# A change to a kernel

A Trainium2 kernel in raw Bass. Each change is traced through the code before it is run; then its result is given, and at the end why.

## The inputs

From the reference program:

~~~python
kernel_name = 'mk_vit_tower_cls_d1_tok_img4096_r4_869221'
~~~

The reference program's inputs, by name, type and shape:

~~~text
x: float32 [32, 128, 64, 2]
cls_tok: float32 [1, 1, 1024]
L0_tok_log_dt: float32 [128]
L0_tok_B: float32 [128, 64, 2]
L0_tok_inv_A_real: float32 [128, 64]
L0_tok_A_imag: float32 [128, 64]
L0_attn_Wq: float32 [1024, 1024]
L0_attn_Wk: float32 [256, 1024]
L0_attn_Wv: float32 [256, 1024]
L0_attn_Wo: float32 [1024, 1024]
L0_ffn_w: float32 [1024, 1024]
L0_ffn_b: float32 [1024]
~~~

## The kernel

This version passes the check below. Parts that the changes do not touch are left out, as marked.

~~~python
from contextlib import ExitStack
from dataclasses import dataclass
import math
from typing import Any
import numpy as np
import concourse.bass as bass
from concourse import mybir
F32 = mybir.dt.float32
F32R = mybir.dt.float32r
BF16 = mybir.dt.bfloat16
I32 = mybir.dt.int32
ALU = mybir.AluOpType
ACT = mybir.ActivationFunctionType
AX = mybir.AxisListType
P = 128
# ... lines 16 to 21 left out
HEADS, HKV, DH = 32, 8, 32
GQ = HEADS // HKV
HALVES = HEADS // 16
EC = L // P
# ... lines 26 to 28 left out
BK = 512
# ... lines 30 to 77 left out
def nth(tile):
    return number(tile) + 1
def fixed(tile):
    return isinstance(tile[0], int)
def at(tile, n):
    return fixed(tile) and number(tile) == n
# ... lines 84 to 89 left out
def at_least(eng, sem, value):
    if isinstance(value, int) and value <= 0:
        return
    eng.wait_ge(sem, value)
# ... lines 94 to 116 left out
W_PREP = (("w_raw", 36928, (4, L), F32), ("wq", 50496, (2, L), BF16))
ATTENTION = (
# ... lines 119 to 124 left out
    ("v_end", 46144, (KV,), F32), ("wq8", 46400, (EC, L), BF16),
# ... lines 126 to 179 left out
def mix_stage(nc, ctx, x, log_dt, B, inv_A, A_im, consts, h_dram, sbuf, psum, cst, ident_b, half_c, less_magic,
              rows_stored, products, rows_out, powers_ready, load_next):
    OUT_BANKS = 4
    S_DECAY, S_TURN = 2 * JB, 2 * JB + 1
    def sem(name):
        return ctx.enter_context(nc.semaphore("mix_" + name))
# ... lines 186 to 256 left out
    def gpsimd(pool):
# ... lines 258 to 261 left out
        def phase(k):
            at_least(pool, sin_done, k - 1)
# ... lines 264 to 285 left out
    def tensor(pe, between):
# ... lines 287 to 294 left out
        for kind, i in TURNS:
            if kind == "g":
                if i % (G_TURNS // 2) == 0:
                    pe.wait_ge(turn_in, 2 + 2 * i // G_TURNS)
                for q in range(4):
                    part, slot = divmod(4 * i + q, JB)
                    mm = nc.tensor.transpose(g_ps[:, part, slot, :],
                                             dup[:, 4 * i + q].rearrange("h n r -> h (n r)"), ident)
                mm.then_inc(turned, 1)
# ... lines 304 to 313 left out
            bank = ps[r % OUT_BANKS]
            if kind == "swap":
                hs = NH // XR
                mm = nc.tensor.matmul(bank[:], swap, c1[:, i * hs:(i + 1) * hs, :].rearrange("p h c -> p (h c)"),
                                      start=True, stop=True)
            elif kind == "x":
                for q in range(4):
                    mm = nc.tensor.transpose(bank[:, q * P:(q + 1) * P],
                                             xin[:, 4 * i + q].rearrange("h n r -> h (n r)"), ident)
            else:
                for q, slot in enumerate((S_DECAY, S_TURN)):
                    mm = nc.tensor.transpose(bank[:, q * P:(q + 1) * P],
                                             dup[:, slot].rearrange("h n r -> h (n r)"), ident)
            mm.then_inc(turned, 1)
        pe.wait_ge(turned_out, len(COPIED))
        for k in range(NCP):
            pe.wait_ge(powers_ready, k + 1)
            for half in range(2):
                if (k, half) != (0, 0):
                    pe.wait_ge(products, 2 * k + half + 1)
                for i in range(PAIRS):
                    if (k, half) == (0, 0):
                        pe.wait_ge(first_products, i + 1)
                    at_least(pe, rows_out, unit(k, half, i) - OUT_BANKS + 1)
                    bank = ps[i]
                    for e in range(2):
                        for jj in range(2):
# ... lines 341 to 343 left out
                            for term in (m1, m2):
                                mm = nc.tensor.matmul(bank[:, cols],
# ... lines 346 to 348 left out
                    mm.then_inc(rows_ready, 1)
                    if (k, half) == (NCP - 1, 1):
                        between(i)
    def scalar(act, between, load_last_rows):
        def copy_round(r):
            kind, i = COPIED[r]
            act.wait_ge(turned, TURNS.index((kind, i)) + 1)
            bank = ps[r % OUT_BANKS]
            if kind == "x":
                nc.scalar.copy(c1[:, :, 4 * i:4 * i + 4].rearrange("p h c -> p c h"),
                               bank[:].rearrange("p (c h) -> p c h", c=4)).then_inc(turned_out, 1)
            elif kind == "swap":
                hs = NH // XR
                nc.scalar.copy(c2[:, i * hs:(i + 1) * hs, :].rearrange("p h c -> p (h c)"),
                               bank[:]).then_inc(turned_out, 1)
            else:
                nc.scalar.copy(rates[:], bank[:, 0:2 * P].rearrange("p (q h) -> p q h", q=2)).then_inc(turned_out, 1)
        def magnitudes(k, h0, n):
            if h0 == 0:
                at_least(act, rows_ready, 2 * PAIRS * (k - 2))
# ... lines 369 to 373 left out
        def sine(k):
            act.wait_ge(fracs, k + 1)
            at_least(act, powers_ready, k)
# ... lines 377 to 398 left out
        for k in range(NCP):
            for half in range(2):
                if k >= 1:
                    act.wait_ge(rows_stored[half], 16 * JB // 2 * k)
                for i in range(PAIRS):
                    act.wait_ge(rows_ready, unit(k, half, i + 1))
                    nc.scalar.copy(ho[:, half, 2 * i:2 * i + 2, :],
# ... lines 406 to 414 left out
    def vector(v):
# ... lines 416 to 425 left out
        def whole(k):
            v.wait_ge(phases, k + 1)
            at_least(v, fracs, k)
# ... lines 429 to 500 left out
        def coefficients(k, half):
            at_least(v, rows_ready, unit(k - 1, half, PAIRS))
# ... lines 503 to 523 left out
        V.tensor_copy(ident_b[:], ident).then_inc(products, 1)
# ... lines 525 to 534 left out
def attention_stage(nc, ctx, cls, h_dram, p_dram, ctx_dram, tail_dram, ml_dram, v0_dram, scale_dram, sbuf, psum, small_sb, cst,
                    ident_b, half_c, less_magic, h_stored, products, rows_out, powers_ready, raw_in, load_w, shared):
# ... lines 537 to 540 left out
    def sem(name):
        return ctx.enter_context(nc.semaphore("att_" + name))
# ... lines 543 to 546 left out
    cls_sb, w_raw, wq, wq8 = sbuf["cls_sb"], sbuf["w_raw"], sbuf["wq"], sbuf["wq8"]
    xT_hi, xT_lo, hbuf, xn, sm = sbuf["xT_hi"], sbuf["xT_lo"], sbuf["hbuf"], sbuf["xn"], sbuf["sm"]
    qT, kT, v_sb, pr, pT, ctxo = sbuf["qT"], sbuf["kT"], sbuf["v_sb"], sbuf["pr"], sbuf["pT"], sbuf["ctxo"]
    ra, rb, rsq, rsk, c_end = sbuf["ra"], sbuf["rb"], sbuf["rsq"], sbuf["rsk"], sbuf["c_end"]
    q_end, k_end, v_end = sbuf["q_end"], sbuf["k_end"], sbuf["v_end"]
    pB, v_new = sbuf["pB"], sbuf["v_new"]
    ml, ri, st, mv, ve, rstd, gate, wmax, wsc, winv = small_sb
    ps = [psum[f"att_ps{i}"] for i in range(8)]
    S_BANK = ps[0:4]
    C_BANK = ps[4]
    Y_BANK = ps[5]
    PROJ = [ps[6], ps[7]]
    h_loaded = [sem(f"h_loaded{i}") for i in range(2)]
    h_end_in = sem("h_end_in")
    v0_out = shared["v0_out"]
    cls_in = sem("cls_in")
    cls_stats = sem("cls_stats")
    cls_var_ready = sem("cls_var_ready")
    cls_rstd_ready = sem("cls_rstd_ready")
    cls_xn_ready = sem("cls_xn_ready")
    turned = sem("turned")
    hi_done = sem("hi_done")
    lo_done = sem("lo_done")
    ROUNDS = [("w", i) for i in range(EC)] + [("x", i) for i in range(XROUNDS)] + \
             [("w", i) for i in range(EC, NBLK * EC)]
    R_MIX, R_ALL = EC, len(ROUNDS)
    R_RAW1 = 2 * EC + XROUNDS
    w_in = [sem(f"w_in{i}") for i in range(2)]
    wmax_ready = sem("wmax_ready")
    w_scaled = sem("w_scaled")
# ... lines 577 to 584 stand in the diff
    var_ready = sem("var_ready")
    rstd_ready = sem("rstd_ready")
    xn_ready = sem("xn_ready")
    x_turned = sem("x_turned")
    x_hi = sem("x_hi")
    x_lo = sem("x_lo")
    projected = sem("projected")
    v_stored = shared["v_stored"]
    rot_ready = sem("rot_ready")
    rope_ready = shared["rope_ready"]
    k_turned = sem("k_turned")
    k_stored = sem("k_stored")
    q_turned = sem("q_turned")
    q_stored = sem("q_stored")
    scored = sem("scored")
    masked = shared["masked"]
    negmax_ready = sem("negmax_ready")
    exp_done = sem("exp_done")
    inverse_ready = sem("inverse_ready")
    p_ready = sem("p_ready")
    p_turned = shared["p_turned"]
    p_parted = shared["p_parted"]
    p_whole = [sem(f"p_whole{i}") for i in range(HALVES)]
    no_keys = sem("no_keys")
    c_end_zero = sem("c_end_zero")
    v_moved = sem("v_moved")
    weighed = shared["weighed"]
    ctx_ready = shared["ctx_ready"]
    ctx_saved = shared["ctx_saved"]
    ctx_stored = shared["ctx_stored"]
    ml_stored = shared["ml_stored"]
    rest_out = shared["rest_out"]
    def group_at(t, s, lag):
        return (shifted(t, -1), s - lag) if s >= lag else (shifted(t, -2), s - lag + STEPS)
    def rounds_at(t, s):
        if at(t, -2):
            return {0: range(8, 12), 2: range(12, 14), 5: range(14, 16), 7: range(16, 18)}.get(s, ())
        if at(t, -1) and s < 4:
            return range(18 + 2 * s, 20 + 2 * s)
        return ()
    def x_bank(n, r):
        return C_BANK if r == 1 and fixed(n) and nth(n) <= 2 else Y_BANK
    def heads_of(g):
        return slice(16 * (g // 4) + g % 4, 16 * (g // 4) + 16, 4)
    def w_round_at(t, s):
        if at(t, -1):
            return {5: 0}.get(s)
        if at(t, 0):
            return {0: 1, 3: 2, 5: 3}.get(s)
        return None
    def w_quantise_at(t, s):
        if at(t, -1):
            return {7: (0, 1)}.get(s, ())
# ... lines 638 to 654 stand in the diff
        body((0, 0))
        body((0, 1))
        body((1, 0))
        body((1, 1))
        with eng.Fori(2, NB // 2 - 1) as m:
            body((m, 0))
            body((m, 1))
        body((NB // 2 - 1, 0))
        body((NB // 2 - 1, 1))
        body((NB // 2, 0))
        body((NB // 2, 1))
    def load_cls(sp):
        sp.dma_start(cls_sb[:], cls.rearrange("a b e -> (a b) e").to_broadcast([P, L])).then_inc(cls_in, 16)
    def load_last_rows(eng, rows, parts):
        eng.wait_ge(rows_out, 8 * NCP)
        for j in parts:
            cols = L // GQ
            eng.dma_start(hbuf[0:NB, 1, j * cols:(j + 1) * cols], rows[NB * j:NB * j + NB]).then_inc(h_end_in, 16)
    def load(eng, t):
        if not at(t, 0):
            eng.wait_ge(xn_ready, XROUNDS * (nth(t) - 1))
        eng.dma_start(hbuf[:, t[1], :], h_dram[bass.ds(number(t), 1)].rearrange("a t e -> (a t) e")
                      ).then_inc(h_loaded[t[1]], 16)
    def sync(sp, load_scales):
        def store(b, half):
            sp.wait_ge(ctx_ready, 2 * number(b) + half + 1)
            sp.dma_start(ctx_dram[bass.ds(number(b), 1), :, half * BK:(half + 1) * BK]
                         .rearrange("a t e -> (a t) e"), ctxo[:, half, :]).then_inc(ctx_stored[half], 16)
        def store_ml(b):
            sp.wait_ge(exp_done, STEPS * number(b) + STEPS)
            sp.dma_start(ml_dram[bass.ds(number(b), 1)], ml[P - 1:P, b[1]].rearrange("p s h -> p (s h)")
                         ).then_inc(ml_stored[b[1]], 16)
        def load_w_pair(i):
            if i < 2:
                sp.wait_ge(turned, R_RAW1)
# ... lines 690 to 695 stand in the diff
                sp.dma_start(p_dram[:, DH * k:DH * (k + 1), q, :].rearrange("g k f -> k g f"),
                             c_end[DH * k:DH * (k + 1)]).then_inc(no_keys, 16)
        def part_p(b, g):
            sp.wait_ge(p_turned, STEPS * number(b) + g + 1)
            for q in range(4):
                keys = min(q + 2, 4)
                sp.dma_start(p_dram[g].rearrange("(k d) q f -> q d k f", k=4)[q, :, 0:keys],
                             pB[DH * q:DH * (q + 1), g % 2, 0:keys].rearrange("d k h f -> d k (h f)")
                             ).then_inc(p_parted[g % 2], 16)
        def whole_p(b, g):
            if at(b, 0) and g == 0:
                sp.wait_ge(quantised, EC)
                sp.wait_ge(no_keys, 48)
            sp.wait_ge(p_parted[g % 2], 256 * number(b) + 64 * (g // 2) + 64)
            sp.dma_start(pT[:, g // 4, g % 4, :], p_dram[g].rearrange("k q f -> k (q f)")
                         ).then_inc(p_whole[g // 4], 16)
        def body(t):
            c = shifted(t, -2)
            if exists(shifted(t, 2), NB) and fixed(t) and number(t) <= 0:
                load(sp, shifted(t, 2))
            if at(t, -2):
                load_w_pair(0)
                load_w_pair(1)
                sp.dma_start(h_dram[NB, NB:P], cls.rearrange("a b e -> (a b) e").to_broadcast([P - NB, L])
# ... lines 720 to 729 stand in the diff
                if s == 4 and exists(c, NB):
                    store(c, 0)
                d, g = group_at(t, s, 4)
                if exists(d, NB):
                    part_p(d, g)
                d, g = group_at(t, s, 5)
                if exists(d, NB):
                    whole_p(d, g)
                if s == 1 and exists(c, NB):
                    store_ml(c)
                if s == 7 and exists(c, NB):
                    store(c, 1)
            if at(t, NB):
                load_scales(sp)
        for half in range(2):
            sp.wait_ge(h_stored[half], 16 * JB // 2 * NCP)
        iterations(sp, body)
    def gpsimd(pool):
        G = nc.gpsimd
        def inverse_deviation(b):
            pool.wait_ge(var_ready, nth(b) + 1)
            G.tensor_tensor(rstd[:], ve[:], half_c[:], ALU.pow).then_inc(rstd_ready, 1)
        def rope_sum(t, blk):
            cols = KV if blk == 0 else BK
            rows = slice(0, NB if last_rows(t) else P)
            pool.wait_ge(rot_ready, NBLK * nth(t) + blk + 1)
            if last_rows(t):
                dst = k_end[rows] if blk == 0 else q_end[rows, (blk - 1) * BK:blk * BK]
            elif blk == 0:
                at_least(pool, k_turned, number(t))
                dst = rsk[:]
            else:
                at_least(pool, q_turned, 2 * number(t) + blk - 1)
# ... lines 763 to 775 left out
        def save_ctx(b, half):
            pool.wait_ge(ctx_ready, 2 * number(b) + half + 1)
            G.tensor_copy(c_end[:, GQ * half:GQ * half + GQ, bass.ds(number(b), 1)],
                          ctxo[:, half, :].rearrange("p (q k) -> p q k", q=GQ)[:, :, P - 1:P]
                          ).then_inc(ctx_saved, 1)
        def body(t):
# ... lines 782 to 785 left out
            for s in range(STEPS):
                if s == 2 and exists(b, NB):
                    pool.wait_ge(v_stored, nth(b) + 1)
                    if not fixed(b) or number(b) >= 2:
                        pool.wait_ge(weighed, 2 * (number(b) - 1))
                        pool.wait_ge(v0_out, 16)
                if s == 3 and has_rows(n) and not last_rows(n):
                    pool.wait_ge(rstd_ready, nth(n) + 1)
                    pool.wait_ge(x_turned, 2 * nth(n))
# ... lines 795 to 818 left out
    def pe_round(pe, r):
# ... lines 820 to 824 left out
        if r >= 4:
            pe.wait_ge(hi_done, r - 3)
            pe.wait_ge(lo_done, r - 3)
# ... lines 828 to 831 left out
        bank = ps[r % 4 + (4 if r < R_MIX else 0)]
        for q in range(4):
            src = xn[:, (4 * i + q) * P:(4 * i + q + 1) * P] if kind == "x" else \
                raw[i // EC][:, q, (i % EC) * P:(i % EC + 1) * P]
            mm = nc.tensor.transpose(bank[:, q * P:(q + 1) * P], src, ident)
        mm.then_inc(turned, 1)
    def tensor(pe, turn_wo, project_first):
        PARTS = ((xT_hi, w_hi), (xT_hi, w_lo), (xT_lo, w_hi))
        def project(t, n0, n1):
            for n in range(n0, n1):
                blk, r = divmod(n, EC * 3)
                e, part = divmod(r, 3)
                q = NBLK * nth(t) + blk
                bank = PROJ[(t[1] + blk) % 2]
                if r == 0:
                    at_least(pe, rot_ready, q - 1)
                    if blk == 2:
                        pe.wait_ge(v_stored, nth(t) + 1)
                    if last_rows(t):
                        done = EC * (blk + 1) + (XROUNDS if blk > 0 else 0)
                        pe.wait_ge(hi_done, done)
                        pe.wait_ge(lo_done, done)
                if blk == 0 and r in (0, EC * 3 // 2):
                    half = r // (EC * 3 // 2)
                    pe.wait_ge(x_hi, 2 * nth(t) + half + 1)
                    pe.wait_ge(x_lo, 2 * nth(t) + half + 1)
                x_part, w_part = PARTS[part]
                tok = 0 if blk == 0 and not last_rows(t) else 1
                mm = nc.tensor.matmul(bank[:], x_part[:, t[1], e, tok:tok + P], w_part[blk][:, e, :],
                                      start=(r == 0), stop=(r == EC * 3 - 1))
                if r == EC * 3 - 1:
                    mm.then_inc(projected, 1)
        def turn_k(t):
            u = number(t)
            pe.wait_ge(rope_ready, NBLK * nth(t) + 1)
            at_least(pe, q_stored, 2 * u)
            pe.wait_ge(x_lo, 2 * nth(t) + 2)
            for a in range(HALVES):
                mm = nc.tensor.transpose(Y_BANK[:, a * P:(a + 1) * P], rsk[:, a * P:(a + 1) * P], ident)
            mm.then_inc(k_turned, 1)
        def turn_q(b, half):
            u = number(b)
            pe.wait_ge(rope_ready, NBLK * nth(b) + 2 + half)
            if half == 0:
                pe.wait_ge(k_stored, u + 1)
                if exists(shifted(b, 1), NB):
                    pe.wait_ge(x_lo, 2 * nth(b) + 4)
            else:
                pe.wait_ge(q_stored, 2 * u + 1)
            for q in range(GQ):
                mm = nc.tensor.transpose(Y_BANK[:, q * P:(q + 1) * P], rsq[:, q * P:(q + 1) * P], ident)
            mm.then_inc(q_turned, 1)
        def turn_x(n, r):
            pe.wait_ge(xn_ready, XROUNDS * nth(n) + r + 1)
            at_least(pe, x_lo, 2 * nth(n) + (r if x_bank(n, r) is Y_BANK else 0))
            at_least(pe, k_stored, number(n))
            for q in range(4):
# ... lines 889 to 914 stand in the diff
                    mm = nc.tensor.matmul(S_BANK[j][:, q * P:(q + 1) * P], qT[rows, half, q, :],
                                          kT[rows, b[1], half, :], start=True, stop=True)
# ... lines 917 to 924 stand in the diff
            for j in range(4):
                g = 4 * half + j
                for q in range(GQ):
                    mm = nc.tensor.matmul(C_BANK[DH * q:DH * (q + 1), j * P:(j + 1) * P],
                                          v_sb[:, b[1], g * DH:(g + 1) * DH],
                                          pT[:, half, j, :].rearrange("p (a h f) -> p h a f", a=4, h=GQ)[:, q],
                                          start=True, stop=True)
            mm.then_inc(weighed, 1)
        def body(t):
            b, c, n = shifted(t, -1), shifted(t, -2), shifted(t, 1)
            per_step = NBLK * EC * 3 // STEPS
            ahead = 4
            for s in range(STEPS):
                if s % 4 == 1 and exists(b, NB):
                    scores(b, s // 4)
                if s == 5 and exists(t, NB):
                    turn_k(t)
                if has_rows(t):
                    project(t, s * per_step, s * per_step + ahead)
                if s == 0 and exists(b, NB):
                    turn_q(b, 0)
                if s == 3 and exists(b, NB):
                    turn_q(b, 1)
                if s == 3 and exists(c, NB):
                    weigh(c, 0)
                if s == 6 and has_rows(n):
                    turn_x(n, 0)
                if s == 7 and has_rows(n):
                    turn_x(n, 1)
                if s == 7 and exists(c, NB):
# ... lines 955 to 962 stand in the diff
                    if s == 0:
                        pe.wait_ge(rot_ready, NBLK * (NB + 1))
                    turn_wo(pe, 2 * s)
                    turn_wo(pe, 2 * s + 1)
                if at(t, NB + 1) and s > 0:
                    project_first(pe, s)
        iterations(pe, body)
    def act_round(act, r):
        kind, i = ROUNDS[r]
        if r == 0:
            act.wait_ge(products, 2 * NCP)
        act.wait_ge(turned, r + 1)
        bank = ps[r % 4 + (4 if r < R_MIX else 0)]
        if kind == "x":
            nc.scalar.copy(xT_hi[:, :, 4 * i:4 * i + 4, 0],
                           bank[:].rearrange("p (c k) -> p c k", c=4)[:, :, 0].unsqueeze(1)
                           .to_broadcast([P, 2, 4])).then_inc(hi_done, 1)
        else:
            nc.scalar.copy(w_hi[i // EC][:, i % EC, :], bank[:]).then_inc(hi_done, 1)
    def scalar(act, copy_wo, split_first, load_wo, load_first):
        def store_k(t):
            act.wait_ge(k_turned, number(t) + 1)
            nc.scalar.copy(kT[:, t[1]], Y_BANK[:, 0:HALVES * P].rearrange("p (a k) -> p a k", a=HALVES)
                           ).then_inc(k_stored, 1)
        def store_q(t, half):
            act.wait_ge(q_turned, 2 * number(t) + half + 1)
            nc.scalar.copy(qT[:, half], Y_BANK[:].rearrange("p (q k) -> p q k", q=GQ)).then_inc(q_stored, 1)
        def exponentials(b, g):
            n = STEPS * number(b) + g
            act.wait_ge(negmax_ready, n + 1)
            at_least(act, p_turned, n - 3)
            for q in range(GQ):
                h = 16 * (g // 4) + 4 * q + g % 4
                a = nc.scalar.activation(pr[:, g % 4, q, :], sm[:, g % 2, q, :], ACT.Exp,
                                         bias=ml[:, b[1], 0, h:h + 1], accum_out=ml[:, b[1], 1, h:h + 1])
            a.then_inc(exp_done, 1)
        def split_x(n, r):
            act.wait_ge(x_turned, 2 * nth(n) + r + 1)
            nc.scalar.copy(xT_hi[:, n[1], 4 * r:4 * r + 4, 1:WHOLE],
                           x_bank(n, r)[:].rearrange("p (c k) -> p c k", c=4)).then_inc(x_hi, 1)
        def store_v(t):
            bank = PROJ[t[1]]
            act.wait_ge(rot_ready, NBLK * nth(t) + 1)
            if last_rows(t):
                for half in range(2):
                    act.wait_ge(h_stored[half], 16 * JB // 2 * NCP)
                nc.scalar.copy(v_end[0:NB], bank[0:NB, KV:2 * KV]).then_inc(v_stored, 1)
                return
            at_least(act, v_moved, number(t))
            nc.scalar.copy(v_new[:], bank[:, KV:2 * KV]).then_inc(v_stored, 1)
        def context(b, half):
            u = 2 * number(b) + half
            act.wait_ge(weighed, u + 1)
            at_least(act, ctx_stored[half], 16 * number(b))
            at_least(act, ctx_saved, u - 1)
# ... lines 1018 to 1030 stand in the diff
                if wo_rounds_at(t, s):
                    copy_wo(act, wo_rounds_at(t, s)[0])
                    copy_wo(act, wo_rounds_at(t, s)[1])
                if s == 0 and exists(shifted(t, 2), NB) and not (fixed(t) and number(t) <= 0):
                    load(act, shifted(t, 2))
                if s == 4 and at(t, 2):
                    act.wait_ge(w_scaled, EC // 2)
                    with nc.allow_non_contiguous_dma(reason="1024 scales"):
                        act.dma_start(scale_dram.rearrange("a (t p) -> (a p) t", p=P), wsc[:]
                                      ).then_inc(scales_out, 16)
                if s == 0 and exists(b, NB):
                    store_q(b, 0)
                if s == 0 and at(t, NB):
                    act.wait_ge(projected, NBLK * (NB + 1))
                    load_first(act)
                    load_wo(act, (1,))
                    split_first(act)
                if s == 3 and exists(b, NB):
                    store_q(b, 1)
                if s == 3 and exists(c, NB):
                    context(c, 0)
                if s == 3 and at(t, NB - 1):
                    act.wait_ge(projected, NBLK * nth(t) + 1)
                    load_wo(act, (0,))
                if s == 4 and has_rows(t):
                    store_v(t)
                if s == 5 and exists(t, NB):
                    store_k(t)
                if s == 6 and has_rows(n):
                    split_x(n, 0)
                if s == 7 and has_rows(n):
                    split_x(n, 1)
                if s == 7 and exists(c, NB):
# ... lines 1064 to 1071 stand in the diff
                if exists(d, NB):
                    exponentials(d, g)
        iterations(act, body)
    def vector(v, lower_wo, split_first):
        V = nc.vector
        def lower_round(r):
            kind, i = ROUNDS[r]
            v.wait_ge(hi_done, r + 1)
            bank = ps[r % 4 + (4 if r < R_MIX else 0)]
            if kind == "x":
                V.tensor_tensor(xT_lo[:, :, 4 * i:4 * i + 4, 0],
                                bank[:].rearrange("p (c k) -> p c k", c=4)[:, :, 0].unsqueeze(1)
                                .to_broadcast([P, 2, 4]),
                                xT_hi[:, :, 4 * i:4 * i + 4, 0].bitcast(F32), ALU.subtract).then_inc(lo_done, 1)
            else:
                V.tensor_tensor(w_lo[i // EC][:, i % EC, :], bank[:], w_hi[i // EC][:, i % EC, :].bitcast(F32),
                                ALU.subtract).then_inc(lo_done, 1)
        def statistics(n):
            u = nth(n)
            if last_rows(n):
                v.wait_ge(h_end_in, 16 * GQ)
            else:
                v.wait_ge(h_loaded[n[1]], 16 * (n[0] + 1))
            rows = slice(0, NB if last_rows(n) else P)
            for q in range(2):
                V.bn_stats(st[rows, q, :], hbuf[rows, n[1], q * BK:(q + 1) * BK]).then_inc(stats, 1)
            v.wait_ge(stats, 2 * u + 2)
            V.memset(gate[:], 0.0)
# ... lines 1100 to 1110 left out
        def split_x(n, r):
            v.wait_ge(x_hi, 2 * nth(n) + r + 1)
            V.tensor_tensor(xT_lo[:, n[1], 4 * r:4 * r + 4, 1:WHOLE],
                            x_bank(n, r)[:].rearrange("p (c k) -> p c k", c=4),
                            xT_hi[:, n[1], 4 * r:4 * r + 4, 1:WHOLE].bitcast(F32), ALU.subtract
                            ).then_inc(x_lo, 1)
        def rotate(t, blk):
            n = NBLK * nth(t) + blk
            heads = HKV if blk == 0 else BK // DH
            cos, sin = (C_CK, C_SK) if blk == 0 else (C_CQ, C_SQ)
            rows = slice(0, P)
            if last_rows(t):
                cos, sin = (C_EK, C_EK + DH) if blk == 0 else (C_EQ, C_EQ + DH)
                rows = slice(0, NB)
            count = rows.stop
            bank = PROJ[(t[1] + blk) % 2][rows, 0:heads * DH].rearrange("p (h d) -> p h d", d=DH)
            a = ra[rows, 0:heads * DH].rearrange("p (h d) -> p h d", d=DH)
            b = rb[rows, 0:heads * DH].rearrange("p (h d) -> p h d", d=DH)
            hd = DH // 2
            v.wait_ge(projected, n + 1)
            at_least(v, rope_ready, n)
            V.tensor_tensor(a, bank, cst[rows, cos:cos + DH].unsqueeze(1).to_broadcast([count, heads, DH]),
                            ALU.mult)
            V.tensor_tensor(b[:, :, 0:hd], bank[:, :, hd:DH],
                            cst[rows, sin:sin + hd].unsqueeze(1).to_broadcast([count, heads, hd]), ALU.mult)
            V.tensor_tensor(b[:, :, hd:DH], bank[:, :, 0:hd],
                            cst[rows, sin + hd:sin + DH].unsqueeze(1).to_broadcast([count, heads, hd]),
                            ALU.mult).then_inc(rot_ready, 1)
        def part_turned(b, g):
            n = STEPS * number(b) + g
# ... lines 1141 to 1147 stand in the diff
            n = STEPS * number(b) + g
            v.wait_ge(scored, 2 * number(b) + g // 4 + 1)
            at_least(v, exp_done, n - 1)
            V.tensor_tensor(sm[:, g % 2], S_BANK[g % 4][:].rearrange("p (q k) -> p q k", q=GQ),
                            cst[:, C_MASK:C_MASK + P].unsqueeze(1).to_broadcast([P, GQ, P]),
                            ALU.add).then_inc(masked, 1)
        def row_maximum(b, g):
            n = STEPS * number(b) + g
            if g == 0 and (not fixed(b) or number(b) >= 2):
                v.wait_ge(ml_stored[b[1]], 16 * b[0])
            v.wait_ge(masked, n + 1)
            V.tensor_reduce(ml[:, b[1], 0, heads_of(g)], sm[:, g % 2], AX.X, ALU.max, negate=True
                            ).then_inc(negmax_ready, 1)
        def inverse(b, g):
            n = STEPS * number(b) + g
            v.wait_ge(exp_done, n + 1)
            at_least(v, p_ready, n - 1)
            V.reciprocal(ri[:, g % 2, :], ml[:, b[1], 1, heads_of(g)]).then_inc(inverse_ready, 1)
        def round_w(i):
            both = slice(2 * i, 2 * i + 2)
            v.wait_ge(w_in[i % 2], 16 * (i // 2 + 1))
            V.tensor_reduce(wmax[:, both], w_raw[:, 2 * (i % 2):2 * (i % 2) + 2, :], AX.X, ALU.max,
                            apply_absolute_value=True).then_inc(wmax_ready, 1)
            v.wait_ge(wmax_ready, i + 1)
            V.tensor_scalar(wsc[:, both], wmax[:, both], 1.0 / 127.0, 1e-8, ALU.mult, ALU.max).then_inc(w_scaled, 1)
            v.wait_ge(w_scaled, i + 1)
            V.reciprocal(winv[:, both], wsc[:, both]).then_inc(winv_ready, 1)
# ... lines 1175 to 1240 left out
def ffn_stage(nc, ctx, bias, h_dram, ctx_dram, tail_dram, v0_dram, scale_dram, ml_dram, out, sbuf, psum, cst, ident_b, half_c,
              small_sb, wo_in, shared, x_turned, scored, rope_ready, xn_ready):
# ... lines 1243 to 1246 left out
    def sem(name):
        return ctx.enter_context(nc.semaphore("ffn_" + name))
    wo_raw, wo_hi, wo_lo, wq8 = sbuf["wo_raw"], sbuf["wo_hi"], sbuf["wo_lo"], sbuf["wq8"]
# ... lines 1250 to 1258 left out
    C_BANK = [psum["ffn_c0"], psum["ffn_c1"]]
    Y_BANK = [psum["ffn_y0"], psum["ffn_y1"]]
    O_BANK = [psum["ffn_o0"], psum["ffn_o1"]]
# ... lines 1262 to 1296 left out
    weighed, masked, p_parted, p_turned = shared["weighed"], shared["masked"], shared["p_parted"], shared["p_turned"]
    ctx_ready = shared["ctx_ready"]
    ctx_stored, ctx_saved, ml_stored = shared["ctx_stored"], shared["ctx_saved"], shared["ml_stored"]
    rest_out, scales_out, v_stored = shared["rest_out"], shared["scales_out"], shared["v_stored"]
    v0_out = shared["v0_out"]
    def last_rows(t):
        return at(t, NB)
    def turned_ctx(n, r):
        return C_BANK[r][:] if last_rows(n) else ctx_in[:, n[1], r * BK:(r + 1) * BK]
# ... lines 1306 to 1336 left out
    def load_scales(sp):
        sp.wait_ge(rope_ready, NBLK * (NB + 1))
        sp.wait_ge(scales_out, 16)
# ... lines 1340 to 1342 left out
    def sync(sp):
# ... lines 1344 to 1356 left out
        def body(t):
# ... lines 1358 to 1370 left out
            if at(t, 2):
                sp.wait_ge(v0_out, 16)
                for q in range(GQ):
                    sp.dma_start(tail_dram[NB:P].rearrange("t (g q d) -> t g q d", g=HKV, q=GQ)[:, :, q, :],
                                 v0_dram.rearrange("o (g d) -> o g d", g=HKV).to_broadcast([P - NB, HKV, DH])
                                 ).then_inc(rest_out, 16)
            if at(t, 3):
                sp.wait_ge(end_ready, 1)
                sp.dma_start(tail_dram[0:NB], ctx_end[0:NB]).then_inc(rest_out, 16)
                sp.wait_ge(rest_out, 16 * (3 + GQ))
# ... lines 1381 to 1389 left out
    def gpsimd(pool):
        def body(t):
# ... lines 1392 to 1403 left out
            if exists(c, NT) and not last_rows(c):
                pool.wait_ge(biased, number(c) + 1)
                pool.wait_ge(scaled, 2 * number(c) + 2)
                at_least(pool, out_stored[c[1]], 16 * c[0])
# ... lines 1408 to 1411 left out
    def project(pe, t, n0, n1):
        u = number(t)
        for n in range(n0, n1):
# ... lines 1415 to 1419 left out
            if r == 0:
                at_least(pe, resid, 2 * u + half - 1)
            c_part, w_part = PARTS[part]
            mm = nc.tensor.matmul(O_BANK[half][:], c_part[:, t[1], e, :], w_part[:, e, half * BK:(half + 1) * BK],
                                  start=(r == 0), stop=(r == PER_HALF - 1))
            if r == PER_HALF - 1:
                mm.then_inc(out_proj, 1)
    def turn_wo(pe, r):
# ... lines 1428 to 1433 left out
        for q in range(4):
            mm = nc.tensor.transpose(O_BANK[r % 2][:, q * P:(q + 1) * P],
                                     wo_raw[:, 4 * b + q, f * P:(f + 1) * P], ident)
        mm.then_inc(wo_turned, 1)
# ... lines 1438 to 1443 left out
    def copy_wo(act, r):
        b, f = divmod(r, EC)
        act.wait_ge(wo_turned, r + 1)
        nc.scalar.copy(wo_hi[:, f, b * BK:(b + 1) * BK], O_BANK[r % 2][:]).then_inc(wo_hi_done, 1)
# ... lines 1448 to 1452 left out
    def upper_ctx(act, n):
# ... lines 1454 to 1457 left out
        for r in range(2):
            if last_rows(n):
                act.wait_ge(c_turned, r + 1)
            nc.scalar.copy(cT_hi[:, n[1], 4 * r:4 * r + 4, :].rearrange("p c k -> p (c k)"),
# ... lines 1462 to 1472 left out
    def tensor(pe):
        def turn_last_rows(n, r):
            pe.wait_ge(ctx_loaded[n[1]], 16 * (n[0] + 1))
            for q in range(4):
                mm = nc.tensor.transpose(C_BANK[r][:, q * P:(q + 1) * P],
                                         ctx_in[:, n[1], (4 * r + q) * P:(4 * r + q + 1) * P], ident)
            mm.then_inc(c_turned, 1)
        def turn_c_end():
            pe.wait_ge(ctx_saved, 2 * NB)
            for c in range(EC):
                mm = nc.tensor.transpose(C_BANK[c // 4][:, (c % 4) * P:(c % 4 + 1) * P], c_end[:, c, :], ident)
            mm.then_inc(c_end_turned, 1)
        def dense_layer(c, half):
            u = number(c)
            if half == 0:
                pe.wait_ge(xq_turned[c[1]], TURN_COUNT * (c[0] + 1))
            at_least(pe, scaled, 2 * u + half - 1)
            for e in range(EC):
                mm = nc.tensor.matmul(Y_BANK[half][:], xqT[:, c[1], e, :], wq8[:, e, half * BK:(half + 1) * BK],
                                      start=(e == 0), stop=(e == EC - 1))
            mm.then_inc(dense, 1)
        def body(t):
            c, n = shifted(t, -1), shifted(t, 1)
            if exists(t, NT) and not at(t, 0):
                project(pe, t, 0, 2 * PER_HALF)
            if last_rows(n):
                turn_last_rows(n, 0)
                turn_last_rows(n, 1)
            if exists(c, NT):
                dense_layer(c, 0)
                dense_layer(c, 1)
            if at(t, 2):
# ... lines 1505 to 1510 stand in the diff
            c, n = shifted(t, -1), shifted(t, 1)
            if exists(n, NT) and not last_rows(n):
                upper_ctx(act, n)
            if last_rows(n):
                upper_ctx(act, n)
            if at(t, 1):
                act.wait_ge(end_args, 1)
                nc.scalar.activation(e_end[0:NB], w_end[0:NB], ACT.Exp).then_inc(end_exp, 1)
        iterations(act, body)
    def vector(v):
        V = nc.vector
        def residual(t, half):
            u = number(t)
            cols = slice(half * BK, (half + 1) * BK)
            if half == 0:
                v.wait_ge(h_loaded[t[1]], 16 * (t[0] + 1))
                at_least(v, biased, u - 1)
            v.wait_ge(out_proj, 2 * u + half + 1)
            V.tensor_tensor(h1[:, t[1], cols], O_BANK[half][:], h_in[t[1]][:, cols], ALU.add).then_inc(resid, 1)
            v.wait_ge(resid, 2 * u + half + 1)
            V.bn_stats(st[:, half, :], h1[:, t[1], cols]).then_inc(stats, 1)
        def variance(t):
            u = number(t)
            v.wait_ge(stats, 2 * u + 2)
            V.memset(gate[:], 0.0)
            V.bn_aggr(mv[:], st[:].rearrange("p a b -> p (a b)")).then_inc(aggr, 1)
            v.wait_ge(aggr, u + 1)
# ... lines 1538 to 1556 left out
        def scale_out(c, half):
# ... lines 1558 to 1562 left out
            at_least(v, out_ready, u - 1)
# ... lines 1564 to 1606 left out
        def end_context():
            v.wait_ge(c_end_turned, 1)
            for a in range(HALVES):
                heads = slice(16 * a, 16 * a + 16)
                t = V.tensor_tensor(
                    ctx_end[R, a * BK:(a + 1) * BK].rearrange("p (j q d) -> p j q d", q=GQ, j=4),
                    C_BANK[a][R].rearrange("p (j q d) -> p j q d", q=GQ, j=4),
# ... lines 1614 to 1647 left out
def program(nc, x, cls_tok, log_dt, B, inv_A, A_im, Wq, Wk, Wv, Wo, w, bias, consts, out):
# ... lines 1649 to 1651 left out
    tail_dram = nc.dram_tensor("ctx_last_rows", (P, L), F32, kind="Internal").ap()
    ml_dram = nc.dram_tensor("softmax_last_rows", (NB, 2 * HEADS), F32, kind="Internal").ap()
    v0_dram = nc.dram_tensor("cls_value", (1, KV), F32, kind="Internal").ap()
    scale_dram = nc.dram_tensor("w_scales", (1, L), F32, kind="Internal").ap()
    with ExitStack() as ctx:
        sbuf = overlaid(nc, ctx, MIX, MIX_LOOP, WEIGHTS, RAW, W_PREP, ATTENTION, WO_RAW, FFN)
        psum = overlaid_banks(
            nc, ctx,
            [(f"mix_ps{i}", (BK,), F32) for i in range(4)] + [("mix_g", (2, JB, NH), F32)],
            [(f"att_ps{i}", (BK,), F32) for i in range(8)],
            [("ffn_c0", (BK,), F32), ("ffn_c1", (BK,), F32), ("ffn_y0", (BK,), F32), ("ffn_y1", (BK,), F32),
             ("ffn_xq", (2 * BK,), BF16), ("ffn_gap", (BK,), F32), ("ffn_o0", (BK,), F32), ("ffn_o1", (BK,), F32)])
        def sb(name, shape, dt=F32):
            return ctx.enter_context(nc.sbuf_tensor(name, [P] + list(shape), dt))
        def sem(name):
            return ctx.enter_context(nc.semaphore(name))
        cst = sb("cst", (C_KEEP,))
        ident_b = sb("ident_b", (P,), BF16)
        half_c = sb("half_c", (1,))
        less_magic = sb("less_magic", (1,))
        att_small = (sb("ml", (2, 2, HEADS)), sb("ri", (2, GQ)), sb("st", (2, 6)), sb("mv", (2,)), sb("ve", (1,)),
                     sb("rstd", (1,)), sb("gate", (1,)), sb("wmax", (EC,)), sb("wsc", (EC,)), sb("winv", (EC,)))
        ffn_small = (sb("ffn_st", (2, 6)), sb("ffn_mv", (2,)), sb("ffn_ve", (1,)), sb("ffn_rstd", (1,)),
                     sb("ffn_gate", (1,)), sb("xm", (1,)), sb("xs", (2, 1)), sb("xi", (1,)))
        raw_in = [sem(f"raw_in{i}") for i in range(NBLK)]
        wo_in = [sem(f"wo_in{i}") for i in range(2)]
        h_stored = [sem(f"h_stored{i}") for i in range(2)]
        products = sem("mix_products")
# ... lines 1680 to 1686 stand in the diff
        def load_qkv(sp):
            raw0 = sbuf["raw0"]
            sp.dma_start(raw0[:, 0:2, :], Wk.rearrange("(t p) e -> p t e", p=P)).then_inc(raw_in[0], 16)
            sp.dma_start(raw0[:, 2:4, :], Wv.rearrange("(t p) e -> p t e", p=P)).then_inc(raw_in[0], 16)
            for b in range(1, NBLK):
                for j in range(4):
                    sp.dma_start(sbuf[f"raw{b}"][DH * j:DH * (j + 1)],
                                 Wq[(b - 1) * BK + j * P:(b - 1) * BK + (j + 1) * P, :]
                                 .rearrange("(q d) e -> d q e", d=DH)).then_inc(raw_in[b], 16)
        def load_wo(sp, halves):
            for b in halves:
                sp.dma_start(sbuf["wo_raw"][:, 4 * b:4 * b + 4, :],
                             Wo[b * BK:(b + 1) * BK, :].rearrange("(t p) f -> p t f", p=P)).then_inc(wo_in[b], 16)
        def load_w(sp, rows, i):
            return sp.dma_start(rows, w[2 * i * P:2 * (i + 1) * P, :].rearrange("(t p) i -> p t i", p=P))
        mix = mix_stage(nc, ctx, x, log_dt, B, inv_A, A_im, consts, h_dram, sbuf, psum, cst, ident_b, half_c, less_magic,
                        h_stored, products, rows_out, powers_ready, load_qkv)
        att, turn_first, copy_first, load_cls, load_last_rows, x_turned, scored, rope_ready, xn_ready = attention_stage(
            nc, ctx, cls_tok, h_dram, p_dram, ctx_dram, tail_dram, ml_dram, v0_dram, scale_dram, sbuf, psum, att_small, cst,
            ident_b, half_c, less_magic, h_stored, products, rows_out, powers_ready, raw_in, load_w, shared)
        ffn, load_first, load_scales, turn_wo, project_first, copy_wo, lower_wo, upper_first, lower_first = ffn_stage(
            nc, ctx, bias, h_dram, ctx_dram, tail_dram, v0_dram, scale_dram, ml_dram, out, sbuf, psum, cst, ident_b, half_c,
            ffn_small, wo_in, shared, x_turned, scored, rope_ready, xn_ready)
        with nc.Block() as block:
            @block.sync
            def _(sp):
                mix.sync(sp, load_cls, load_last_rows)
                att.sync(sp, load_scales)
                ffn.sync(sp)
# ... lines 1716 to 1751 left out
~~~

## The check

Each version is built for the chip and then run in the instruction-level simulator with its race detector on. The run must end, and the outputs must be finite and agree with the reference within bounds. A version can fail by a data race, a semaphore race, a deadlock, NaN or inf, wrong values, a read of memory that it has not written, or a refusal by the build. The simulator fills memory that was never written with NaN and refuses most reads of bytes that still belong to an earlier tile.

## Change 1, to the kernel above

~~~diff
--- before.py
+++ after.py
@@ -577,8 +577,7 @@
     winv_ready = sem("winv_ready")
     w_rounded = sem("w_rounded")
     quantised = sem("quantised")
-    w_turned = sem("w_turned")
-    w_stored = sem("w_stored")
+    w_turned = shared["w_turned"]
     scales_out = shared["scales_out"]
     stats = sem("stats")
     aggr = sem("aggr")
@@ -638,17 +637,9 @@
         if at(t, 0):
             return {2: (2, 3), 4: (4, 5), 7: (6, 7)}.get(s, ())
         return ()
-    def w_turns_at(t, s):
-        if at(t, 0):
-            return {1: (0, 1), 3: (2, 3), 6: (4, 5)}.get(s, ())
-        if at(t, 1):
-            return {0: (6,), 2: (7,)}.get(s, ())
-        return ()
     def wo_rounds_at(t, s):
         n = STEPS if at(t, NB + 1) else 0
         return (2 * (s + n) - 2, 2 * (s + n) - 1) if at(t, NB) and s > 0 or at(t, NB + 1) and s == 0 else None
-    def w_bank(u):
-        return S_BANK[u % 4] if u < 6 else C_BANK
     def iterations(eng, body):
         body((-1, 0))
         body((-1, 1))
@@ -690,6 +681,9 @@
             else:
                 sp.wait_ge(quantised, 2 * i - 2)
             load_w(sp, w_raw[:, 2 * (i % 2):2 * (i % 2) + 2, :], i).then_inc(w_in[i % 2], 16)
+        def turn_w(u):
+            sp.wait_ge(quantised, u + 1)
+            sp.dma_start(wq8[:, :, u * P:(u + 1) * P], wq[:, u % 2, :], transpose=True).then_inc(w_turned, 16)
         def no_later_keys():
             sp.wait_ge(c_end_zero, 1)
             for k, q in ((2, 0), (3, 0), (3, 1)):
@@ -720,10 +714,18 @@
                              ).then_inc(rest_out, 16)
                 sp.dma_start(h_dram[NB, 0:NB], h_dram[0:NB, P - 1, :]).then_inc(rest_out, 16)
             if at(t, 0):
+                turn_w(0)
+                turn_w(1)
                 load_w_pair(2)
+                turn_w(2)
+                turn_w(3)
                 load_w_pair(3)
+                turn_w(4)
+                turn_w(5)
                 no_later_keys()
             if at(t, 1):
+                turn_w(6)
+                turn_w(7)
                 sp.wait_ge(v_moved, 1)
                 sp.dma_start(v0_dram, v_sb[0:1, 0, :]).then_inc(v0_out, 16)
             for s in range(STEPS):
@@ -889,26 +891,10 @@
                 mm = nc.tensor.transpose(x_bank(n, r)[:, q * P:(q + 1) * P],
                                          xn[:, (4 * r + q) * P:(4 * r + q + 1) * P], ident)
             mm.then_inc(x_turned, 1)
-        def turn_w(u):
-            pe.wait_ge(quantised, u + 1)
-            if u == 0:
-                pe.wait_ge(hi_done, R_ALL)
-                pe.wait_ge(lo_done, R_ALL)
-            if u < 6:
-                at_least(pe, w_stored, u - 3)
-            else:
-                pe.wait_ge(x_lo, 2 * nth((0, 1)) + 2)
-                pe.wait_ge(w_stored, u)
-            bank = w_bank(u)[:].bitcast(BF16)
-            for i in range(EC):
-                mm = nc.tensor.transpose(bank[:, i * P:(i + 1) * P], wq[:, u % 2, i * P:(i + 1) * P], ident_b[:])
-            mm.then_inc(w_turned, 1)
         def scores(b, half):
             at_least(pe, masked, STEPS * number(b) + 4 * half)
             pe.wait_ge(q_stored, 2 * number(b) + half + 1)
             pe.wait_ge(k_stored, number(b) + 1)
-            if at(b, 0) and half == 0:
-                pe.wait_ge(w_stored, 6)
             for q in range(GQ):
                 for j in range(4):
                     rows = slice(DH * j, DH * (j + 1))
@@ -917,8 +903,6 @@
             mm.then_inc(scored, 1)
         def weigh(b, half):
             u = number(b)
-            if at(b, 0) and half == 0:
-                pe.wait_ge(w_stored, EC)
             pe.wait_ge(p_whole[half], 64 * (u + 1))
             pe.wait_ge(v_moved, u + 1)
             at_least(pe, ctx_ready, 2 * u + half)
@@ -955,8 +939,6 @@
                     weigh(c, 1)
                 for r in rounds_at(t, s):
                     pe_round(pe, r)
-                for u in w_turns_at(t, s):
-                    turn_w(u)
                 if has_rows(t):
                     project(t, s * per_step + ahead, (s + 1) * per_step)
                 if at(t, NB):
@@ -1018,13 +1000,9 @@
             nc.scalar.copy(ctxo[:, half, :], C_BANK[:]).then_inc(ctx_ready, 1)
         def quantise_w(u):
             act.wait_ge(w_rounded, u + 1)
-            at_least(act, w_turned, u - 1)
+            at_least(act, w_turned, 16 * (u - 1))
             nc.scalar.activation(wq[:, u % 2, :], w_raw[:, u % 4, :], ACT.Identity, bias=less_magic[:]
                                  ).then_inc(quantised, 1)
-        def store_w(u):
-            act.wait_ge(w_turned, u + 1)
-            nc.scalar.copy(wq8[:, :, u * P:(u + 1) * P],
-                           w_bank(u)[:].bitcast(BF16).rearrange("p (i k) -> p i k", i=EC)).then_inc(w_stored, 1)
         def body(t):
             b, c, n = shifted(t, -1), shifted(t, -2), shifted(t, 1)
             for s in range(STEPS):
@@ -1064,8 +1042,6 @@
                     context(c, 1)
                 for r in rounds_at(t, s):
                     act_round(act, r)
-                for u in w_turns_at(t, s):
-                    store_w(u)
                 for u in w_quantise_at(t, s):
                     quantise_w(u)
                 d, g = group_at(t, s, 1)
@@ -1141,7 +1117,7 @@
             v.wait_ge(p_ready, n + 1)
             at_least(v, p_parted[g % 2], 256 * number(b) + 64 * (g // 2))
             if at(b, 0) and g == 0:
-                v.wait_ge(w_turned, EC)
+                v.wait_ge(w_turned, 16 * EC)
             V.transpose(pB[:, g % 2].rearrange("p k h f -> p h k f"),
                         pr[:, g % 4].rearrange("p h (k f) -> p h k f", k=4)).then_inc(p_turned, 1)
         def mask(b, g):
@@ -1505,6 +1481,7 @@
                 turn_c_end()
         pe.wait_ge(ctx_ready, 2 * NB)
         pe.wait_ge(masked, 8 * NB)
+        pe.wait_ge(shared["w_turned"], 16 * EC)
         iterations(pe, body)
     def scalar(act):
         def body(t):
@@ -1680,7 +1657,7 @@
         rows_out = sem("mix_rows_out")
         powers_ready = sem("mix_powers_ready")
         shared = {name: sem(name) for name in ("v_stored", "rope_ready", "masked", "p_turned", "weighed",
-                                               "ctx_ready", "ctx_saved", "rest_out", "scales_out", "v0_out")}
+                                               "ctx_ready", "ctx_saved", "w_turned", "rest_out", "scales_out", "v0_out")}
         shared["ctx_stored"] = [sem(f"ctx_stored{i}") for i in range(2)]
         shared["p_parted"] = [sem(f"p_parted{i}") for i in range(2)]
         shared["ml_stored"] = [sem(f"ml_stored{i}") for i in range(2)]
~~~

### Trace

1. The diff in its order, without judgement.
 - Semaphores: `w_turned` becomes `shared["w_turned"]`, and `w_stored` goes.
 - Helpers `w_turns_at` and `w_bank` go.
 - SP gains `turn_w(u)`, a transposing DMA from `wq[:, u % 2, :]` to `wq8[:, :, u*P:(u+1)*P]`, +16 on `w_turned`.
 - SP body: turns 0 to 5 at t=0, mixed with `load_w_pair(2)` and `load_w_pair(3)`; turns 6 and 7 at t=1.
 - PE: `turn_w` goes with its waits (`hi_done`/`lo_done` at `R_ALL`, `x_lo`, `w_stored`); `scores` and `weigh` lose their `w_stored` waits.
 - ACT: `quantise_w` waits `16 * (u - 1)`; `store_w` goes.
 - Vector: `part_turned` waits `16 * EC`.
 - FFN PE: a wait for `w_turned` at `16 * EC`. The `shared` dict gains the name.

2. Operands of the new DMA. The source is [128, 1024] bf16 and the destination [128, 8, 128] bf16, both SBUF. The Trainium skill's DMA page asks for HWDGE, a 2-byte dtype, an SBUF destination, a partition count in multiples of 16 and 32-byte alignment. SP is HWDGE. The table offsets count words: `v_end` at 46144 with 256 words ends at 46400, where `wq8` starts; `wq8` takes 8*1024/2 = 4096 words and ends at 50496, where `wq` starts. Byte offsets are 185600 and 201984, both multiples of 32, and the u step is 256 bytes. The old store gave `wq8[p, i, k] = wq[k, i*128+p]`; a blockwise transpose gives the same. Whether the builder accepts the 3-D destination is not printed, so no refusal can be derived.

3. Are the bytes of `wq8` free at turn 0? Old raw weights might lie there. Rounds total 8 + 2 + 16 = 26; ACT runs 18 to 25 at t=-1, s=0..3, each after `act.wait_ge(turned, r + 1)`. ACT reaches `quantise_w(0)` at t=-1, s=7. SP waits `quantised >= 1`, hence all 26 PE rounds are finished, the reads of raw data among them. The left-out table rows are not guessed at.

4. Waits lost with PE `turn_w`. `scores(0, 0)` at t=1, s=1 writes ps[0:4], last used by rounds 22 to 25. The deleted `hi_done`/`lo_done` waits at 26 covered them. Is anything left? `project` for the last rows (nth 0) has `done = EC * (blk + 1) + XROUNDS` for blk 2: 24 + 2 = 26, on both semaphores, on PE. That closes S_BANK. C_BANK in `weigh` no longer follows a w turn; its `x_bank` use, rows nth<=2 with r=1, is drained by `x_lo`: `turn_q(0, 0)` at t=1 waits `x_lo >= 2*nth + 4` = 6, which covers nth 2. The first `weigh` comes at t=2, s=3, later.

5. Can SP deadlock? At t=0: turns 0 and 1 need `quantised` 1 and 2, given by ACT at t=-1, s=7. `load_w_pair(2)` needs 2. Turns 2 and 3 need 3 and 4, from ACT at t=0, s=2, which needs `w_turned` 16 and 32 from turns 0 and 1 already issued, and w pair 1 already requested at t=-2. `load_w_pair(3)` needs 4. Turns 4 and 5 need 5 and 6 from ACT s=4, fed by pair 2 and by `w_turned` 48 and 64 (turns 2 and 3). At t=1, turns 6 and 7 need 7 and 8 from ACT t=0, s=7, fed by pair 3 and by 80 and 96 (turns 4 and 5). SP has no live `part_p` at t=0, since `group_at` gives b < 0. Rows for t=1 were issued by `load(sp, shifted(t, 2))` earlier, and for t=2 ahead of the turns. No cycle shows.

6. Final consumers. `part_turned(0, 0)` waits 128 and FFN PE waits 128. Eight DMAs give 8*16 = 128 in all, so only the complete set can meet either wait. `pB` and the `dense_layer` reads are sound on this count.

7. The intermediate consumer: `at_least(act, w_turned, 16 * (u - 1))`, before `wq[:, u % 2, :]` is overwritten. For u = 2 the threshold is 16, meant to say that turn 0 has finished reading `wq[:, 0]`. Formerly each count was one PE instruction completing in program order. Does 16 still mean that?
 - SP issues `turn_w(0)` and `turn_w(1)` back to back. Both gates, `quantised` 1 and 2, can already hold at t=0, and SP does not wait for turn 0's completion between them.
 - Each DMA's 16 is made of separate engine completions. The Trainium skill's DMA page says that completion is not FIFO per issuing engine, that two DMAs in flight sharing one semaphore can meet an intermediate threshold with the later one's increments, and that each in-flight slot needs its own.
 - So 16 may be 9 from turn 0 and 7 from turn 1. ACT then writes row block 2 into `wq[:, 0, :]` while turn 0 may still be reading it.

8. Is the wait saved by another edge? Before that activation ACT waits only `w_rounded >= 3`, which follows pair 1's load and the vector rounding, not any turn. SP's own `quantised` waits run in the other direction. For u = 3 the threshold is 32; turn 2 needs only `quantised >= 3`, set by `quantise_w(2)`, so turns 0, 1 and 2 may all be in flight and turn 2 can supply part of 32. u = 4 and 5 (48, 64) and u = 6 and 7 (80, 96) repeat this with the pairs (2, 3) and (4, 5). No printed line closes it.

9. How the neighbours do it: `w_in[i % 2]`, `h_loaded[t[1]]` and `p_parted[g % 2]` split by slot, and their waits stand at totals of what may be outstanding. `w_turned` is the one DMA stream with partial thresholds on a single semaphore.

10. Weighing. Banks, the final counts and progress hold. The fault is the ambiguous threshold in `quantise_w(2)`, met first at t=0, s=2: increments of turn 1 can satisfy a wait meant for turn 0. The structure is present on every schedule, though the actual overwrite of `wq` is only possible on some. The forecast is a semaphore race, with a data race on `wq` as its consequence. The remaining doubts are the builder's view of the transposed destination and whether the detector treats two DMAs of one queue as ordered.

Verdict before the run: it fails with a semaphore race (chance of passing: 17 in 100).

### Result

The version failed with a semaphore race.

~~~text
SemaphoreRace: Activation (I-5478) waits for semaphore $117 w_turned >= 16, which can be met by SP (I-175) (incremented it to 16) and also by SP (I-177) (incremented it to 32): on hardware the wait may pass after either.
~~~

## Trying a fix

Step 7 found it: Activation's `w_turned >= 16` is the wait of `quantise_w(2)`, and SP I-175 and I-177 are turns 0 and 1. Each slot `u % 2` needs its own semaphore, as step 9 shows for neighbours, which also mends the later thresholds of step 8.

~~~diff
--- before.py
+++ after.py
@@ -684,5 +684,5 @@
         def turn_w(u):
             sp.wait_ge(quantised, u + 1)
-            sp.dma_start(wq8[:, :, u * P:(u + 1) * P], wq[:, u % 2, :], transpose=True).then_inc(w_turned, 16)
+            sp.dma_start(wq8[:, :, u * P:(u + 1) * P], wq[:, u % 2, :], transpose=True).then_inc(w_turned[u % 2], 16)
         def no_later_keys():
             sp.wait_ge(c_end_zero, 1)
@@ -1001,5 +1001,5 @@
         def quantise_w(u):
             act.wait_ge(w_rounded, u + 1)
-            at_least(act, w_turned, 16 * (u - 1))
+            at_least(act, w_turned[u % 2], 16 * (u // 2))
             nc.scalar.activation(wq[:, u % 2, :], w_raw[:, u % 4, :], ACT.Identity, bias=less_magic[:]
                                  ).then_inc(quantised, 1)
@@ -1118,5 +1118,6 @@
             at_least(v, p_parted[g % 2], 256 * number(b) + 64 * (g // 2))
             if at(b, 0) and g == 0:
-                v.wait_ge(w_turned, 16 * EC)
+                for i in range(2):
+                    v.wait_ge(w_turned[i], 16 * EC // 2)
             V.transpose(pB[:, g % 2].rearrange("p k h f -> p h k f"),
                         pr[:, g % 4].rearrange("p h (k f) -> p h k f", k=4)).then_inc(p_turned, 1)
@@ -1482,5 +1483,6 @@
         pe.wait_ge(ctx_ready, 2 * NB)
         pe.wait_ge(masked, 8 * NB)
-        pe.wait_ge(shared["w_turned"], 16 * EC)
+        for i in range(2):
+            pe.wait_ge(shared["w_turned"][i], 16 * EC // 2)
         iterations(pe, body)
     def scalar(act):
@@ -1658,5 +1660,6 @@
         powers_ready = sem("mix_powers_ready")
         shared = {name: sem(name) for name in ("v_stored", "rope_ready", "masked", "p_turned", "weighed",
-                                               "ctx_ready", "ctx_saved", "w_turned", "rest_out", "scales_out", "v0_out")}
+                                               "ctx_ready", "ctx_saved", "rest_out", "scales_out", "v0_out")}
+        shared["w_turned"] = [sem(f"w_turned{i}") for i in range(2)]
         shared["ctx_stored"] = [sem(f"ctx_stored{i}") for i in range(2)]
         shared["p_parted"] = [sem(f"p_parted{i}") for i in range(2)]
~~~

For u = 2 to 7 the waits become 16, 16, 32, 32, 48, 48 on the slot's semaphore. Turn u itself follows `quantised >= u + 1`, so it cannot feed the wait before `quantise_w(u)`. Both final waits ask 64 per slot, the full four turns. The two semaphores equal the number before the change. What remains is a fault hidden so far: values of the 3-D transposed destination, or an overlay in left-out rows. Passing is likelier than not. Chance of passing: 79 in 100.

The patched version passed the check.

The pass confirms the per-slot counts, and it also shows no fault behind the first in the simulator; the patched version was not run on a chip. The patch cures the fault: each partial wait is now the full total that its slot can have received. It gives up no overlap and keeps the whole change, since turns of different parity may still be in flight together. The printed lines show no other wait to mend.

## Why change 1 failed

A wait on a semaphore that counts DMAs proves that the DMAs it counts have landed only if every other DMA that adds to that semaphore does so after the wait, or after the counted increments. The rule comes from the message and from the Trainium skill's DMA page. Before the change, each count was one increment by a PE transpose, and PE completes these in program order. By the page a chip could be harmed: ACT may overwrite rows that turn 0 still reads (not run).

The trace in hindsight. The forecast was right. Steps 7 and 8 decided it and hold. Step 9's claim that `w_turned` is the one such stream rests on the printed lines, since several are left out, and step 3 left the overlay of `wq8` partly unresolved for the same reason. The runs answer both doubts of step 10: the transposing DMA with its 3-D destination was built, and its values passed in the patched version, while the message shows that for this wait the detector does not take issue from one engine as order of completion. The patched version still leaves out the PE waits that change 1 removed, which supports step 4 in the simulator, and its run ended, which supports step 5.

To carry over. When an in-order engine's work is moved to DMAs, do not merely multiply its semaphore thresholds by 16. For each partial wait, list the DMAs on the same semaphore that it does not count. Each must add its increments after the wait or after the counted ones; where one can come earlier, give it another semaphore or order it later.
